# A change to a kernel

A Trainium2 kernel in Tile for eight cores. Each change is traced through the code before it is run; then its result is given, and at the end why.

## The inputs

From the reference program:

~~~python
kernel_name = 'mk_adaln_d1_jaxref_r8_296332'
~~~

The reference program's inputs, by name, type and shape, before any split over the cores:

~~~text
L0_attn_x: bfloat16 [16, 256, 128]
L0_attn_W: bfloat16 [128, 384]
L0_attn_b: bfloat16 [384]
L0_ffn_gamma_light: bfloat16 [128]
L0_ffn_wq_light: bfloat16 [128, 512]
L0_ffn_wkv_light: bfloat16 [128, 1024]
L0_ffn_wo_light: bfloat16 [512, 128]
L0_ffn_q_routing_token: bfloat16 [128]
L0_ffn_kv_routing_token: bfloat16 [128]
L0_ffn_gamma_heavy: bfloat16 [128]
L0_ffn_wq_heavy: bfloat16 [128, 512]
L0_ffn_wkv_heavy: bfloat16 [1024, 128]
L0_ffn_wo_heavy: bfloat16 [512, 128]
L0_c: bfloat16 [16, 128]
L0_wmod: bfloat16 [128, 768]
~~~

## The kernel

This version passes the check below. Parts that the changes do not touch are left out, as marked.

~~~python
import math
import random
import numpy as np
import concourse.bass as bass
from concourse import mybir
F32 = mybir.dt.float32
BF = mybir.dt.bfloat16
ALU = mybir.AluOpType
AF = mybir.ActivationFunctionType
EN = mybir.EngineType
SH = ("core_a", "core_b", "hbm")
LN2 = math.log(2.0)
KF = 144.0
# ... lines 14 to 20 stand in the diff
    def __init__(self, buf, idx, chain=()):
        self.buf, self.idx, self.chain = buf, idx, chain
    def __getitem__(self, idx):
        return View(self.buf, self.idx, self.chain + (("__getitem__", (idx,), {}),))
# ... lines 25 to 28 left out
    def get(self):
        v = self.buf.tile[self.idx]
        for name, a, k in self.chain:
            v = getattr(v, name)(*a, **k)
        return v
    def mask(self):
        idx = self.idx if isinstance(self.idx, tuple) else (self.idx,)
        p = idx[0]
        if isinstance(p, slice) and p.start is not None and p.stop is not None and p.start % 64 == 0 and p.stop % 64 == 0:
            p = slice(p.start // 64, p.stop // 64)
        else:
            p = slice(None)
        m = np.zeros(self.buf.mshape, bool)
        m[(p,) + idx[1:]] = True
        return m.reshape(-1)
class Buf:
    def __init__(self, name, shape, dt, ring=None, tile=None, ready=0.0):
        self.name, self.shape, self.dt, self.ring, self.tile, self.ready = name, shape, dt, ring, tile, ready
        self.mshape = (2,) + tuple(shape[1:])
        self.acc = []
        self.psum = ring is not None
# ... lines 50 to 60 stand in the diff
            def __getattr__(self, meth):
                return lambda *a, **k: rec.record([(name, meth, a, k)])
        return E()
    def __enter__(self):
        self.cur = []
        return self
    def __exit__(self, *exc):
        calls, self.cur = self.cur, None
        self.add([("tensor", sum(self.cost("tensor", c) for c in calls), calls)], calls)
    def flex(self, *alts):
        self.add([(a[0], self.cost(a[0], a), [a]) for a in alts], [alts[0]])
    def record(self, call):
        if self.cur is not None:
            self.cur += call
        else:
            e = call[0][0]
            self.add([(e, self.cost(e, call[0]), call)], call)
# ... lines 78 to 84 stand in the diff
        return out, vs
    def cost(self, eng, call):
        out, ins = self.views(call)
        m = out.mask()
        full = m.reshape(2, -1).any(0).sum()
        n = float(full)
# ... lines 91 to 121 stand in the diff
                op.bufs.append(buf)
            for o, om, ow in buf.acc:
                if o is not op and (w or ow or (buf.psum and o.opts[0][0] != opts[0][0])) and (buf.psum and not (w or ow) or (m & om).any()):
                    op.deps.add(o)
        for a in acc:
            a[0].acc.append((op, a[1], a[2]))
        for d in op.deps:
            d.succ.append(op)
        self.ops.append(op)
    LAT = {"tensor": 110.0, "vector": 120.0, "scalar": 150.0, "gpsimd": 150.0}
    def levels(self):
# ... lines 133 to 141 stand in the diff
            for b in op.bufs:
                if b.ring:
                    touch[b] = touch.get(b, 0) + 1
        done = {b: 0.0 for b in touch}
        slots = {r: [None] * k for r, (_, k) in self.rings.items()}
        has = set()
        free = {"tensor": 0.0, "vector": 0.0, "scalar": 0.0, "gpsimd": 0.0}
        ready = [op for op in self.ops if not left[op]]
        start, end, eng = {}, {}, {}
# ... lines 151 to 174 stand in the diff
            order.append(op)
            for b in op.bufs:
                if b.ring:
                    if b not in has:
                        sl = slots[b.ring]
# ... lines 180 to 184 left out
            for q in op.succ:
                base[q] = max(base[q], s + c + self.LAT[e])
                left[q] -= 1
                if not left[q]:
# ... lines 189 to 202 stand in the diff
        pos = {op: i for i, op in enumerate(order)}
        last = 0.0
        for op in sorted(order, key=lambda o: (start[o], pos[o])):
            e = eng[op]
            if e == "tensor":
# ... lines 208 to 222 stand in the diff
    with tc.sbuf_pool(name="sb", bufs=1) as sb, \
            tc.psum_pool(name="psa", bufs=2) as psa, \
            tc.psum_pool(name="psm", bufs=3) as psm, \
            tc.psum_pool(name="psn", bufs=1) as psn:
        rec = Recorder(nc, {"a": (psa, 2), "m": (psm, 3)})
        V, S, G, T = nc.vector, nc.scalar, nc.gpsimd, nc.tensor
        D = nc.sync.dma_start
        uid = [0]
        def st(name, shape, dt=F32, ready=0.0):
            return Buf(name, shape, dt, tile=sb.tile(shape, dt, name=name), ready=ready)
        def ring(r, shape, dt=F32):
            uid[0] += 1
            return Buf("%s%d" % (r, uid[0]), list(shape), dt, ring=r)
        def pa(name, shape=(128, 2, 512), dt=F32):
            return ring("a", shape, dt)
        def pm(name, shape=(128, 512), dt=F32):
            return ring("m", shape, dt)
        S.preload_act_table_set("natural_log_exp_and_others")
        xb = [st("xb%d" % b, [128, 2, 128], BF, 2700.0 + 700 * b) for b in range(2)]
# ... lines 242 to 245 left out
        W = st("W", [128, 384], BF, 4900.0)
# ... lines 247 to 252 left out
        D(out=crow.tile[:], in_=ins["L0_c"][:])
        D(out=xb[0].tile[:], in_=xr[:, 0:2, :])
        D(out=xb[1].tile[:], in_=xr[:, 2:4, :])
        D(out=wmod.tile[:], in_=ins["L0_wmod"][:])
        D(out=brow.tile[:], in_=ins["L0_attn_b"][:].rearrange("(t d) -> t d", t=3))
        D(out=W.tile[:], in_=ins["L0_attn_W"][:])
        D(out=rows2.tile[0:1, :], in_=ins["L0_ffn_gamma_light"][:].unsqueeze(0))
        D(out=rows2.tile[1:2, :], in_=ins["L0_ffn_gamma_heavy"][:].unsqueeze(0))
        D(out=rows2.tile[2:3, :], in_=ins["L0_ffn_q_routing_token"][:].unsqueeze(0))
        D(out=wl.tile[:, 0:512], in_=ins["L0_ffn_wq_light"][:])
        D(out=wl.tile[:, 512:1536], in_=ins["L0_ffn_wkv_light"][:])
        D(out=wkvh.tile[:], in_=ins["L0_ffn_wkv_heavy"][:].rearrange("(h p) d -> p h d", p=128))
        D(out=wqh.tile[:], in_=ins["L0_ffn_wq_heavy"][:])
        D(out=wol.tile[:], in_=ins["L0_ffn_wo_light"][:].rearrange("(k p) d -> p k d", p=128))
        D(out=woh.tile[:], in_=ins["L0_ffn_wo_heavy"][:].rearrange("(k p) d -> p k d", p=128))
        def select(t, n, cmp, fill, cm=1, step=-1):
            G.affine_select(out=t, in_=t, compare_op=cmp, fill=fill, base=0, pattern=[[step, n]], channel_multiplier=cm)
        idb = st("idb", [128, 128], BF, 1550.0)
        G.memset(idb.tile[:], 1.0)
        select(idb.tile[:], 128, ALU.is_equal, 0.0)
        eps = st("eps", [128, 1], F32, 1400.0)
        V.memset(eps.tile[:], 1e-5)
        ones = st("ones", [128, 128], BF, 1400.0)
# ... lines 276 to 291 stand in the diff
        V.memset(vv.tile[:, :, :, :, 64:65], 1.0)
# ... lines 293 to 303 stand in the diff
        silu = st("silu", [128, 2], BF)
        mod = st("mod", [128, 6, 2])
        mod1 = st("mod1", [128, 2, 2])
        xn = st("xn", [128, 4, 128], BF)
        h1T = st("h1T", [128, 2, 256], BF)
        bvb = st("bvb", [128, 128], BF)
        gsg = st("gsg", [128, 2, 2])
        gab = st("gab", [128, 2, 2])
        gate = st("gate", [128, 2, 2])
        dg = st("dg", [128, 2, 2, 128], BF)
        Wv = st("Wv", [128, 2, 128], BF)
        gbb = st("gbb", [128, 2, 128])
        qk = st("qk", [128, 2, 2, 256], BF)
        P1 = st("P1", [128, 2, 384], BF)
        x1 = st("x1", [128, 4, 128])
        R1 = st("R1", [128, 4])
        z = st("z", [128, 4, 128])
        h2 = st("h2", [128, 512])
        sq = st("sq", [128, 512], BF)
        xh = st("xh", [128, 512], BF)
        rnb = st("rnb", [128, 512])
        wlg = st("wlg", [128, 1536], BF)
        wqg = st("wqg", [128, 512], BF)
        wh = st("wh", [128, 2, 512], BF)
        wo = st("wo", [128, 2, 2, 4, 128], BF)
# ... lines 329 to 335 stand in the diff
        S.activation(sg[:, :], cols[:, 0:2], AF.Exp, scale=-1.0)
        V.tensor_scalar(sg[:, :], sg[:, :], 1.0, None, op0=ALU.add)
        V.reciprocal(sg[:, :], sg[:, :])
        V.tensor_mul(silu[:, :], sg[:, :], cols[:, 0:2])
# ... lines 340 to 358 left out
        def norm(l, dst, src, b):
            for c in range(2):
                i = 2 * b + c
                V.tensor_scalar(dst[:, i, :], src[b][:, c, :] if l == 0 else src[:, i, :], mv[:, l, i, 0:1], rs[:, l, i:i + 1],
                                op0=ALU.subtract, op1=ALU.mult)
        def tpose(l, b):
            tp = pm("tp", [128, 256], F32 if l else BF)
            with rec:
# ... lines 367 to 411 stand in the diff
                T.matmul(o1[:, 1, :], P1[:, b, 128:256], v1[:, 2 * b, :], start=True, stop=False)
                T.matmul(o1[:, 1, :], P1[:, b, 256:384], v1[:, 2 * b + 1, :], start=False, stop=True)
            V.reciprocal(R1[:, 2 * b:2 * b + 2], o1[:, :, 128])
# ... lines 415 to 419 left out
            tp = tpose(1, b)
            sl = slice(b * 256, (b + 1) * 256)
            S.activation(sq[:, sl], tp[:, :], AF.Square, scale=mod1[:, 1, b:b + 1], bias=mod[:, 3, b:b + 1])
            V.tensor_scalar(h2[:, sl], tp[:, :], mod1[:, 1, b:b + 1], mod[:, 3, b:b + 1], op0=ALU.mult, op1=ALU.add)
            ssb = pm("ssb", [128, 256])
            T.matmul(ssb[:, :], ones[:, :], sq[:, sl], start=True, stop=True)
# ... lines 426 to 431 stand in the diff
        rT3 = pm("rT3", [128, 4], BF)
        T.transpose(rT3[:, 0:3], rows2[:, :], idb[0:3, 0:3])
        V.tensor_copy(cols[:, 5:8], rT3[:, 0:3])
# ... lines 435 to 437 left out
        for i in range(2):
            kvp = pa("kvp", [128, 4, 128], BF)
            with rec:
                for h in range(4):
                    T.transpose(kvp[:, h, :], wkvh[:, 4 * i + h, :], idb[:, :])
            S.activation(wh[:, :, i * 256:(i + 1) * 256].rearrange("p kv (h d) -> p kv h d", h=4),
                         kvp[:, :, :].rearrange("p h (kv d) -> p kv h d", kv=2), AF.Copy, scale=cols[:, 6:7])
# ... lines 445 to 524 stand in the diff
        kT = st("kT", [128, 2, 4, 512], BF)
        qT = st("qT", [128, 2, 4, 512], BF)
        acc = st("acc", [128, 4, 128])
        res = st("res", [128, 4, 128], BF)
        PL = st("PL", [128, 4, 2, 4, 128], BF)
        PH = st("PH", [128, 2, 2, 8, 256], BF)
        RR = st("RR", [128, 2, 4, 2, 4])
        on = st("on", [128, 2, 4, 2, 4, 64], BF)
        oT = st("oT", [128, 2, 4, 4, 128], BF)
        def wcol(w, lo, n):
            buf, o = w
# ... lines 536 to 553 stand in the diff
                for n in range(2):
                    T.matmul(p[:, n, :], xh[:, (c + n) * 128:(c + n + 1) * 128], wcol(WV[i], 0, 512), start=True, stop=True)
            evac(vv[:, i, c:c + 2, :, 0:64], p[:, :, :].rearrange("p n (h d) -> p n h d", h=8))
        def light_scores(w):
            sc = pa("sc")
            tk = slice(w * 128, (w + 1) * 128)
            with rec:
                for j in range(4):
                    for hf in range(2):
                        ps = slice(hf * 64, hf * 64 + 64)
                        T.matmul(sc[:, hf, j * 128:(j + 1) * 128], kT[ps, 0, j, tk], qT[ps, 0, j, tk], start=True, stop=True)
            S.activation(PL[:, w].rearrange("p a b c -> p a (b c)"), sc[:, :, :], AF.Exp, scale=0.125)
        def heavy_scores(b, jp, kc):
            qs = slice(b * 256, (b + 1) * 256)
            tk = slice(b * 256 + kc * 128, b * 256 + kc * 128 + 128)
            sc = pa("sc")
            with rec:
                for jj in range(2):
                    j = 2 * jp + jj
                    for hf in range(2):
                        ps = slice(hf * 64, hf * 64 + 64)
                        T.matmul(sc[:, hf, jj * 256:(jj + 1) * 256], kT[ps, 1, j, tk], qT[ps, 1, j, qs], start=True, stop=True)
            S.activation(PH[:, b, kc, 4 * jp:4 * jp + 4, :].rearrange("p (jj hf) q -> p hf jj q", hf=2),
                         sc[:, :, :].rearrange("p hf (jj q) -> p hf jj q", jj=2), AF.Exp, scale=0.125)
# ... lines 578 to 586 left out
        def out_chunk(i, c):
# ... lines 588 to 594 left out
            with rec:
                for k in range(4):
                    T.matmul(y[:, :], oT[:, i, c, k, :], wo[:, i, b, k, :], start=k == 0, stop=k == 3)
            if i == 0:
# ... lines 599 to 604 stand in the diff
            out_chunk(0, w)
        def heavy_av(c):
            b, qh = c // 2, c % 2
# ... lines 608 to 651 stand in the diff
~~~

## The check

Each version is built for the chip and then run in the instruction-level simulator with its race detector on. The run must end, and the outputs must be finite and agree with the reference within bounds. A version can fail by a data race, a semaphore race, a deadlock, NaN or inf, wrong values, a read of memory that it has not written, or a refusal by the build. The simulator fills memory that was never written with NaN and refuses most reads of bytes that still belong to an earlier tile. Tile gives a tile its slot at its first write; tiles of one tag take their slots in the order in which the code first writes them, while other ready work may be reordered; a deadlock over slots is found when the kernel is built. The race detector takes semaphore waits and drains, with what follows from them, as order. Queue order serves between TensorE's matmuls and transposes, except in the row-tile case below; on another engine it does not order a compute instruction's write after an earlier compute instruction's read, whatever the distance. It also counts as data races, when nothing orders them, two engines on one PSUM bank and 32-partition quadrant, reads included; two matmuls from different row tiles of one tiling mode into one bank and quadrant; and two Pool instructions in which different Q7 cores both read or both write the same 16 partitions, the cores being counted from each operand's start partition. A wait on an engine's compute instruction covers its earlier compute instructions. Most reads of SBUF or PSUM bytes last written under another tensor's name are refused, padding included.

## Change 1, to the kernel above

~~~diff
--- before.py
+++ after.py
@@ -14,7 +14,8 @@
 NT = 50
 SOLVES = 6
 OFF, CLAMP = 40.0, 87.0
-TRIES = [(w, 0, 0.0) for w in (0.0, 0.02, 0.05, 0.1, 0.2, 0.4, 0.8)]
+FILL = 0.75
+TRIES = [(w, b, win, s, n) for w in (1.0, 2.0) for b in (0.0, 1000.0) for win in (10.0, 50.0) for s, n in ((0, 0.0), (1, 1000.0), (2, 1000.0), (3, 3000.0), (4, 3000.0))]
 def input_shard_spec():
     return {"L0_attn_x": (SH, None, None), "L0_c": (SH, None)}
 class View:
@@ -50,11 +51,11 @@
     def __getitem__(self, idx):
         return View(self, idx)
 class Op:
-    __slots__ = ("n", "opts", "calls", "deps", "succ", "bufs", "ready", "bl", "start", "end", "eng")
+    __slots__ = ("n", "opts", "calls", "deps", "succ", "bufs", "ready", "bl", "part")
 class Recorder:
     def __init__(self, nc, rings):
         self.nc, self.rings = nc, rings
-        self.ops, self.cur = [], None
+        self.ops, self.cur, self.part, self.last, self.direct = [], None, 1, [], False
     def engine(self, name):
         rec = self
         class E:
@@ -78,7 +79,7 @@
     @staticmethod
     def views(call):
         _, meth, a, k = call
-        vs = [v for v in a if isinstance(v, View)] + [v for n, v in k.items() if isinstance(v, View) and n != "out"]
+        vs = [v for v in a if isinstance(v, View)] + [v for n, v in k.items() if isinstance(v, View) and n not in ("out", "accum_out")]
         out = k.get("out")
         if out is None:
             out, vs = vs[0], vs[1:]
@@ -91,31 +92,49 @@
         aps = sum(v.idx != slice(None) and v.buf.shape != out.buf.shape and not v.chain and v.mask().reshape(2, -1).any(0).sum() == 1 for v in ins)
         if eng == "tensor":
             f32 = ins[0].buf.dt == F32 or ins[1].buf.dt == F32
-            return max(60.0, (2.2 if f32 else 0.55) * n)
+            half = 0.5 if ins[0].mask().reshape(2, -1).any(1).sum() == 1 and ins[0].buf.shape[0] == 128 else 1.0
+            return max(264.0 if f32 else 40.0, (2.1 if f32 else 0.52) * n * half)
         if eng == "scalar":
             return 60 + 0.833 * n + 93 * aps
         if eng == "vector":
+            if call[1] == "tensor_tensor_scan":
+                return 190.0
             if call[1] == "bn_stats":
                 return 202.0
-            half = any(v.buf.psum and v.buf.dt == BF for v in ins) and aps == 0
-            return 66 + (0.52 if half else 1.04) * n + 60 * aps
+            ps = [v.buf.dt for v in ins if v.buf.psum]
+            fast = BF in ps or not ps and out.buf.dt == BF and all(v.buf.dt == BF for v in ins if v.mask().reshape(2, -1).any(0).sum() > 1)
+            return 66 + (0.52 if fast else 1.04) * n + (60 if ps else 28) * aps
         if call[1] == "affine_select":
             return 240.0
         if call[1] == "tensor_copy":
-            return 60 + 0.96 * n
-        if call[1] == "tensor_mul":
-            return 2.2 * n
-        return 60 + n if call[3].get("op0") == ALU.mult else 5.4 * n
+            return 123 + 0.84 * n
+        if call[1] in ("tensor_mul", "tensor_sub"):
+            return 137 + 1.9 * n
+        return 232 + 0.84 * n if call[3].get("op0") == ALU.mult else 5.4 * n
+    def do(self, bufs, calls):
+        for b in bufs:
+            if b.ring and b.tile is None:
+                pool, _ = self.rings[b.ring]
+                b.tile = pool.tile(list(b.shape), b.dt, name=b.name, tag=b.ring)
+        for en, meth, a, k in calls:
+            f = getattr(getattr(self.nc, en), meth)
+            f(*[v.get() if isinstance(v, View) else v for v in a],
+              **{n: v.get() if isinstance(v, View) else v for n, v in k.items()})
     def add(self, opts, calls):
+        if self.direct:
+            self.do([v.buf for c in calls for v in c[2] + tuple(c[3].values()) if isinstance(v, View)], opts[0][2])
+            return
         op = Op()
         op.n, op.opts, op.calls, op.deps, op.succ, op.bufs = len(self.ops), opts, calls, set(), [], []
-        op.ready = 0.0
+        op.ready, op.part = 0.0, self.part
         acc = []
         for c in calls:
             out, ins = self.views(c)
             for v in ins:
                 acc.append((v.buf, v.mask(), False))
-            acc.append((out.buf, out.mask(), True))
+            for v in (out, c[3].get("accum_out")):
+                if v is not None:
+                    acc.append((v.buf, v.mask(), True))
         for buf, m, w in acc:
             op.ready = max(op.ready, buf.ready)
             if buf not in op.bufs:
@@ -133,9 +152,11 @@
         for op in reversed(self.ops):
             c, e = op.opts[0][1], op.opts[0][0]
             op.bl = c + max((self.LAT[e] + s.bl for s in op.succ), default=0.0)
-    def simulate(self, w, seed, noise):
+    def simulate(self, w, boost, win, seed, noise):
         rnd = random.Random(seed)
-        pr = {op: op.bl * w + rnd.random() * noise for op in self.ops}
+        pr = {op: op.bl * w - op.n * 10.0 + rnd.random() * noise + (0.0 if op.part else boost) for op in self.ops}
+        return self.run(pr, win)
+    def run(self, pr, win):
         left = {op: len(op.deps) for op in self.ops}
         touch = {}
         for op in self.ops:
@@ -151,24 +172,21 @@
         base = {op: op.ready for op in self.ops}
         order = []
         while ready:
-            best = None
+            avail = {r: min(0.0 if o is None else (done[o] + 100.0 if touch[o] == 0 else 1e9) for o in sl) for r, sl in slots.items()}
+            cand = []
             for op in ready:
                 t = base[op]
                 for b in op.bufs:
                     if b.ring and b not in has:
-                        t = max(t, min(0.0 if o is None else (done[o] + 100.0 if touch[o] == 0 else 1e9) for o in slots[b.ring]))
+                        t = max(t, avail[b.ring])
                 if t >= 1e9:
                     continue
-                for e, c, _ in op.opts:
-                    s = max(t, free[e])
-                    key = s + (c if len(op.opts) > 1 else op.opts[0][1]) * 0.0 - pr[op]
-                    if len(op.opts) > 1:
-                        key += 0.001 * (s + c)
-                    if best is None or key < best[0]:
-                        best = (key, op, e, s, c)
-            if best is None:
+                e, c, _ = min(op.opts, key=lambda o: max(t, free[o[0]]) + o[1])
+                cand.append((max(t, free[e]), op, e, c))
+            if not cand:
                 return None
-            _, op, e, s, c = best
+            lim = min(x[0] for x in cand) + win
+            s, op, e, c = max((x for x in cand if x[0] <= lim), key=lambda x: pr[x[1]])
             ready.remove(op)
             start[op], end[op], eng[op] = s, s + c, e
             free[e] = s + c
@@ -189,14 +207,17 @@
                     ready.append(q)
         if len(order) < len(self.ops):
             return None
-        return max(end.values()), order, start, end, eng
+        t = 0.0
+        for f in sorted(end[o] for o in self.last):
+            t = max(t, f + 3400.0) + 1456.0
+        return t, order, start, end, eng
     def best(self, tries):
         self.levels()
         r = None
-        for w, seed, noise in tries:
-            q = self.simulate(w, seed, noise)
+        for t in tries:
+            q = self.simulate(*t)
             if q and (r is None or q[0] < r[0]):
-                r = q + ((w, seed, noise),)
+                r = q + (t,)
         return r
     def issue(self, plan, filler=None):
         _, order, start, end, eng, _ = plan
@@ -208,15 +229,7 @@
                 if filler:
                     filler(last, start[op])
                 last = end[op]
-            for b in op.bufs:
-                if b.ring and b.tile is None:
-                    pool, _ = self.rings[b.ring]
-                    b.tile = pool.tile(list(b.shape), b.dt, name=b.name, tag=b.ring)
-            calls = next(c for x, _, c in op.opts if x == e)
-            for en, meth, a, k in calls:
-                f = getattr(getattr(self.nc, en), meth)
-                f(*[v.get() if isinstance(v, View) else v for v in a],
-                  **{n: v.get() if isinstance(v, View) else v for n, v in k.items()})
+            self.do(op.bufs, next(c for x, _, c in op.opts if x == e))
 def kernel(tc, ins, outs):
     nc = tc.nc
     out = outs[0]
@@ -276,16 +289,14 @@
         V.memset(ones.tile[:], 1.0)
         mneg = st("mneg", [128, 3, 128], BF, 2000.0)
         V.memset(mneg.tile[:], 0.0)
-        select(mneg.tile[:, 0, :], 128, ALU.is_ge, -30000.0, cm=-1, step=1)
-        select(mneg.tile[:, 2, :], 128, ALU.is_ge, -30000.0, cm=-1, step=1)
+        select(mneg.tile[:, 0, :], 128, ALU.is_ge, -1e30, cm=-1, step=1)
+        select(mneg.tile[:, 2, :], 128, ALU.is_ge, -1e30, cm=-1, step=1)
         idf = st("idf", [128, 128], F32, 2300.0)
         G.tensor_copy(idf.tile[:], idb.tile[:])
         rbias = st("rbias", [128, 1], F32, 1400.0)
         V.memset(rbias.tile[:], 0.5 * math.log(128.0) + 15 * LN2)
         v1 = st("v1", [128, 4, 129], BF, 1400.0)
         V.memset(v1.tile[:, :, 128:129], 1.0)
-        kinv = st("kinv", [128, 128], F32, 1400.0)
-        V.memset(kinv.tile[:], 1.0 / KF)
         tri = st("tri", [128, 128], BF, 1400.0)
         V.memset(tri.tile[:], 1.0)
         vv = st("vv", [128, 2, 4, 8, 65], BF, 1400.0)
@@ -293,11 +304,6 @@
         U0 = (256.0 / KF) * math.exp(OFF)
         xt = st("xt", [128, 2, NT], F32, 1400.0)
         V.memset(xt.tile[:], U0)
-        mt = st("mt", [128, 2, 2, NT], F32, 1400.0)
-        V.memset(mt.tile[:, 0], U0 * KF / 128.0)
-        V.memset(mt.tile[:, 1], 0.0)
-        sat = st("sat", [128, 2, 2, NT], BF, 1400.0)
-        V.memset(sat.tile[:], 0.0)
         V, S, G, T = (rec.engine(n) for n in ("vector", "scalar", "gpsimd", "tensor"))
         cols = st("cols", [128, 8])
         sg = st("sg", [128, 2])
@@ -329,7 +335,7 @@
         bst = st("bst", [128, 2, 4, 6])
         mv = st("mv", [128, 2, 4, 2])
         rs = st("rs", [128, 2, 4])
-        nb = Buf("nb", [128, 512], F32, tile=psn.tile([128, 512], F32, name="nb", tag="n"))
+        warm = psn.tile([128, 512], F32, name="warm", tag="n")
         rT = pm("rT", [128, 8], BF)
         T.transpose(rT[:, 0:2], crow[:, :], idb[0:2, 0:2])
         V.tensor_copy(cols[:, 0:2], rT[:, 0:2])
@@ -367,45 +373,39 @@
                 for c in range(2):
                     T.transpose(tp[:, c * 128:(c + 1) * 128], (z if l else xn)[:, 2 * b + c, :], (idf if l else idb)[:, :])
             return tp
+        nmr = st("nmr", [128, 2])
         for b in range(2):
+            rec.part = b
             bn(0, xb, b)
-            norm(0, xn, xb, b)
+            if b == 0:
+                norm(0, xn, xb, b)
+            else:
+                V.scalar_tensor_tensor(nmr[:, :], mv[:, 0, 2:4, 0], -1.0, rs[:, 0, 2:4], op0=ALU.mult, op1=ALU.mult)
+                for c in range(2):
+                    a = (xn[:, 2 + c, :], xb[1][:, c, :], rs[:, 0, 2 + c:3 + c], nmr[:, c:c + 1]), dict(op0=ALU.mult, op1=ALU.add)
+                    rec.flex(("vector", "tensor_scalar") + a, ("gpsimd", "tensor_scalar") + a)
         for b in range(2):
+            rec.part = b
             tp = tpose(0, b)
             if b == 0:
                 V.tensor_scalar(h1T[:, b, :], tp[:, :], mod1[:, 0, b:b + 1], mod[:, 0, b:b + 1], op0=ALU.mult, op1=ALU.add)
             else:
                 S.activation(h1T[:, b, :], tp[:, :], AF.Identity, scale=mod1[:, 0, b:b + 1], bias=mod[:, 0, b:b + 1])
+        rec.part = 0
         rT2 = pm("rT2", [128, 4], BF)
         T.transpose(rT2[:, 0:3], brow[:, :], idb[0:3, 0:3])
         V.tensor_copy(cols[:, 2:5], rT2[:, 0:3])
-        V.tensor_copy(bvb[:, :], cols[:, 4:5].broadcast_to([128, 128]))
-        for b in range(2):
-            V.tensor_scalar(dg[:, 0, b, :], idb[:, :], gate[:, 0, b:b + 1], None, op0=ALU.mult)
-            G.tensor_scalar(dg[:, 1, b, :], idb[:, :], gate[:, 1, b:b + 1], 1.0, op0=ALU.mult, op1=ALU.mult)
+        a = (bvb[:, :], cols[:, 4:5].broadcast_to([128, 128])), {}
+        rec.flex(("vector", "tensor_copy") + a, ("gpsimd", "tensor_copy") + a)
+        for i in range(2):
+            for b in range(2):
+                a = (dg[:, i, b, :], idb[:, :], gate[:, i, b:b + 1], 1.0), dict(op0=ALU.mult, op1=ALU.mult)
+                rec.flex(("vector", "tensor_scalar") + a, ("gpsimd", "tensor_scalar") + a)
         gps = pm("gps", [128, 256])
         T.matmul(gps[:, :], ones[:, :], dg[:, 0].rearrange("p b d -> p (b d)"), start=True, stop=True)
         for b in range(2):
             V.tensor_mul(Wv[:, b, :], gps[:, b * 128:(b + 1) * 128], W[:, 256:384])
-        for b in range(2):
-            pq = pm("pq", [128, 256]), pm("pk", [128, 256])
-            for i in range(2):
-                T.matmul(pq[i][:, :], W[:, i * 128:(i + 1) * 128], h1T[:, b, :], start=True, stop=True)
-            V.tensor_scalar(qk[:, b, 1, :], pq[1][:, :], cols[:, 3:4], None, op0=ALU.add)
-            S.activation(qk[:, b, 0, :], pq[0][:, :], AF.Identity, bias=cols[:, 2:3])
-            sc = pa("sc1", [128, 384])
-            with rec:
-                T.matmul(sc[:, :], idb[:, :], mneg[:, :, :].rearrange("p a b -> p (a b)"), start=True, stop=False)
-                T.matmul(sc[:, 0:256], qk[:, b, 1, 0:128], qk[:, b, 0, :], start=False, stop=False)
-                T.matmul(sc[:, 256:384], qk[:, b, 1, 128:256], qk[:, b, 0, 128:256], start=False, stop=True)
-            S.activation(P1[:, b, :], sc[:, :], AF.Exp, scale=128 ** -0.5)
-            pv = pm("pv", [128, 2, 128])
-            with rec:
-                for c in range(2):
-                    T.matmul(pv[:, c, :], bvb[:, :], dg[:, 0, b, :], start=True, stop=False)
-                    T.matmul(pv[:, c, :], h1T[:, b, c * 128:(c + 1) * 128], Wv[:, b, :], start=False, stop=True)
-            rec.flex(("vector", "tensor_copy", (v1[:, 2 * b:2 * b + 2, 0:128], pv[:, :, :]), {}),
-                     ("scalar", "copy", (v1[:, 2 * b:2 * b + 2, 0:128], pv[:, :, :]), {}))
+        def after_scores(b):
             o1 = pa("o1", [128, 2, 129])
             with rec:
                 T.matmul(o1[:, 0, :], P1[:, b, 0:128], v1[:, 2 * b, :], start=True, stop=True)
@@ -426,6 +426,28 @@
             S.activation(rnb[:, sl], ssb[:, :], AF.Ln, scale=float(2 ** 30))
             S.activation(rnb[:, sl], rnb[:, sl], AF.Exp, scale=-0.5, bias=rbias[:, :])
             V.scalar_tensor_tensor(xh[:, sl], rnb[:, sl], 1e12 * math.sqrt(128.0), h2[:, sl], op0=ALU.min, op1=ALU.mult)
+        for b in range(2):
+            rec.part = b
+            pq = pm("pq", [128, 256]), pm("pk", [128, 256])
+            for i in range(2):
+                T.matmul(pq[i][:, :], W[:, i * 128:(i + 1) * 128], h1T[:, b, :], start=True, stop=True)
+            V.tensor_scalar(qk[:, b, 1, :], pq[1][:, :], cols[:, 3:4], None, op0=ALU.add)
+            S.activation(qk[:, b, 0, :], pq[0][:, :], AF.Identity, bias=cols[:, 2:3])
+            sc = pa("sc1", [128, 384])
+            with rec:
+                T.matmul(sc[:, :], idb[:, :], mneg[:, :, :].rearrange("p a b -> p (a b)"), start=True, stop=False)
+                T.matmul(sc[:, 0:256], qk[:, b, 1, 0:128], qk[:, b, 0, :], start=False, stop=False)
+                T.matmul(sc[:, 256:384], qk[:, b, 1, 128:256], qk[:, b, 0, 128:256], start=False, stop=True)
+            S.activation(P1[:, b, :], sc[:, :], AF.Exp, scale=128 ** -0.5)
+            pv = pm("pv", [128, 2, 128])
+            with rec:
+                for c in range(2):
+                    T.matmul(pv[:, c, :], bvb[:, :], dg[:, 0, b, :], start=True, stop=False)
+                    T.matmul(pv[:, c, :], h1T[:, b, c * 128:(c + 1) * 128], Wv[:, b, :], start=False, stop=True)
+            rec.flex(("vector", "tensor_copy", (v1[:, 2 * b:2 * b + 2, 0:128], pv[:, :, :]), {}),
+                     ("scalar", "copy", (v1[:, 2 * b:2 * b + 2, 0:128], pv[:, :, :]), {}))
+            after_scores(b)
+        rec.part = 1
         gps1 = pm("gps1", [128, 256])
         T.matmul(gps1[:, :], ones[:, :], dg[:, 1].rearrange("p b d -> p (b d)"), start=True, stop=True)
         S.copy(gbb[:, :, :], gps1[:, :].rearrange("p (b d) -> p b d", b=2))
@@ -445,80 +467,113 @@
         for i, w in enumerate((wol, woh)):
             for b in range(2):
                 G.tensor_mul(wo[:, i, b], w[:, :, :], gbb[:, b, :].unsqueeze(1).broadcast_to([128, 4, 128]))
+        M1 = NT - 1
+        NG = 384
+        good = st("good", [128, NG], BF, 1400.0)
+        nc.vector.memset(good.tile[:], 1.0)
+        def between(lo, hi, v, a, b):
+            n = v.mask().reshape(2, -1).any(0).sum()
+            for o, x, op in ((lo, a, ALU.is_ge), (hi, b, ALU.is_le)):
+                G.tensor_scalar(good[:, o:o + n], v, x, 1.0, op0=op, op1=ALU.mult)
+        between(0, 4, R1[:, 0:4], 1e-30, 1e25)
         scol = st("scol", [128, 4])
         E4 = st("E4", [128, 2, 2])
-        scp = nb[:, 200:204]
-        with rec:
-            for c in range(4):
-                T.matmul(nb[:, 200 + c:201 + c], h2[:, c * 128:(c + 1) * 128], cols[:, 7:8], start=True, stop=True)
-        V.tensor_scalar(E4[:, :, :].rearrange("p a b -> p (a b)"), scp, OFF, CLAMP, op0=ALU.add, op1=ALU.min)
-        S.activation(E4[:, :, :], E4[:, :, :], AF.Exp)
-        V.tensor_copy(scol[:, :], scp)
-        M1 = NT - 1
-        at = st("at", [128, 2, NT])
-        def nw(i):
-            return nb[:, i * 2 * NT:(i + 1) * 2 * NT]
-        for _ in range(SOLVES):
-            V.tensor_tensor(sat[:, :, :, 1:NT], E4[:, :, :].rearrange("p b h -> p h b").unsqueeze(3).broadcast_to([128, 2, 2, M1]),
-                            xt[:, :, 0:M1].unsqueeze(1).broadcast_to([128, 2, 2, M1]), op=ALU.is_ge)
+        Es = st("Es", [128, 2, 2, 2], BF)
+        at = st("at", [128, 2, M1])
+        below = st("below", [128, 2, 2, M1], BF)
+        def scores(b):
+            scp = pm("scp", [128, 2])
             with rec:
                 for h in range(2):
-                    T.matmul(nw(0), ones[:, :], sat[:, h].rearrange("p b n -> p (b n)"), start=h == 0, stop=h == 1)
-            for h in range(2):
-                for b in range(2):
-                    V.tensor_scalar(mt[:, h, b, 1:NT], xt[:, b, 0:M1], E4[:, b, h:h + 1], E4[:, b, h:h + 1], op0=ALU.is_gt, op1=ALU.mult)
-            with rec:
-                for h in range(2):
-                    T.matmul(nw(1), kinv[:, :], mt[:, h].rearrange("p b n -> p (b n)"), start=h == 0, stop=h == 1)
-            V.tensor_scalar(at[:, :, :].rearrange("p b n -> p (b n)"), nw(0), 1.0 / KF, None, op0=ALU.mult)
-            V.tensor_tensor_scan(xt[:, :, :].rearrange("p b n -> p (b n)"), at[:, :, :].rearrange("p b n -> p (b n)"),
-                                 nw(1), 0.0, op0=ALU.mult, op1=ALU.add)
-        srp = pm("srp")
+                    c = 2 * b + h
+                    T.matmul(scp[:, h:h + 1], h2[:, c * 128:(c + 1) * 128], cols[:, 7:8], start=True, stop=True)
+            V.tensor_copy(scol[:, 2 * b:2 * b + 2], scp[:, :])
+            return scp
+        above = st("above", [128, 2, 2, M1], BF)
+        def newton(b):
+            scp = scores(b)
+            V.tensor_scalar(E4[:, b, :], scp[:, :], OFF, CLAMP, op0=ALU.add, op1=ALU.min)
+            S.activation(E4[:, b, :], E4[:, b, :], AF.Exp)
+            V.tensor_scalar(Es[:, 0, b, :], E4[:, b, :], 1.0 / KF, None, op0=ALU.mult)
+            V.scalar_tensor_tensor(Es[:, 1, b, :], E4[:, b, :], 1.0 / KF, Es[:, 0, b, :], op0=ALU.mult, op1=ALU.subtract)
+            xbc = xt[:, b, 0:M1].unsqueeze(1).broadcast_to([128, 2, M1])
+            ebc = E4[:, b, :].unsqueeze(2).broadcast_to([128, 2, M1])
+            for _ in range(SOLVES):
+                V.tensor_tensor(below[:, b], xbc, ebc, op=ALU.is_gt)
+                nw = pm("nw", [128, 2, M1])
+                with rec:
+                    for h in range(2):
+                        T.matmul(nw[:, 0, :], ones[:, :], below[:, b, h, :], start=h == 0, stop=h == 1)
+                    for h in range(2):
+                        for i in range(2):
+                            T.matmul(nw[:, 1, :], Es[:, i, b, h:h + 1].broadcast_to([128, 128]), below[:, b, h, :],
+                                     start=h + i == 0, stop=h + i == 2)
+                V.tensor_scalar(at[:, b, :], nw[:, 0, :], -1.0 / KF, 256.0 / KF, op0=ALU.mult, op1=ALU.add)
+                V.tensor_tensor_scan(xt[:, b, 1:NT], at[:, b, :], nw[:, 1, :], U0, op0=ALU.mult, op1=ALU.add)
+            V.tensor_tensor(above[:, b], xbc, ebc, op=ALU.is_gt)
+        for b in range(2):
+            rec.part = b
+            newton(b)
+        ab = above[:, :, :, :].rearrange("p b h n -> p (b h n)")
+        G.tensor_sub(ab, ab, below[:, :, :, :].rearrange("p b h n -> p (b h n)"))
+        G.tensor_mul(ab, ab, ab)
+        G.tensor_scalar(good[:, 136:332], ab, -1.0, 1.0, op0=ALU.mult, op1=ALU.add)
         scb = st("scb", [128, 4, 128])
-        G.tensor_copy(scb[:, :, :], scol[:, :].unsqueeze(2).broadcast_to([128, 4, 128]))
-        with rec:
-            for c in range(4):
-                T.transpose(srp[:, c * 128:(c + 1) * 128], scb[:, c, :], idf[:, :])
         srow = st("srow", [128, 512])
-        rec.flex(("scalar", "copy", (srow[:, :], srp[:, :]), {}), ("vector", "tensor_copy", (srow[:, :], srp[:, :]), {}))
+        def score_rows():
+            srp = pm("srp")
+            G.tensor_copy(scb[:, :, :], scol[:, :].unsqueeze(2).broadcast_to([128, 4, 128]))
+            with rec:
+                for c in range(4):
+                    T.transpose(srp[:, c * 128:(c + 1) * 128], scb[:, c, :], idf[:, :])
+            rec.flex(("scalar", "copy", (srow[:, :], srp[:, :]), {}), ("vector", "tensor_copy", (srow[:, :], srp[:, :]), {}))
         gt = st("gt", [128, 4, 256], BF)
         eq = st("eq", [128, 4, 128], BF)
-        for c in range(4):
-            b, hh = c // 2, c % 2
-            base = b * 256
-            sc = scol[:, c:c + 1]
-            dgr = srow[:, base + hh * 128: base + hh * 128 + 128]
-            ot = srow[:, base + (1 - hh) * 128: base + (1 - hh) * 128 + 128]
-            G.tensor_scalar(gt[:, c, (1 - hh) * 128:(1 - hh) * 128 + 128], ot, sc, 1.0,
-                            op0=ALU.is_le if hh == 0 else ALU.is_lt, op1=ALU.mult)
-            G.tensor_scalar(gt[:, c, hh * 128:hh * 128 + 128], dgr, sc, 1.0, op0=ALU.is_lt, op1=ALU.mult)
-            G.tensor_scalar(eq[:, c, :], dgr, sc, 1.0, op0=ALU.is_equal, op1=ALU.mult)
-            G.affine_select(out=eq[:, c, :], in_=eq[:, c, :], compare_op=ALU.is_gt, fill=0.0, base=0,
-                            pattern=[[1, 128]], channel_multiplier=-1)
+        sel = st("sel", [128, 2, 2])
+        def ranks():
+            for c in range(4):
+                b, hh = c // 2, c % 2
+                base = b * 256
+                sc = scol[:, c:c + 1]
+                dgr = srow[:, base + hh * 128: base + hh * 128 + 128]
+                ot = srow[:, base + (1 - hh) * 128: base + (1 - hh) * 128 + 128]
+                G.tensor_scalar(gt[:, c, (1 - hh) * 128:(1 - hh) * 128 + 128], ot, sc, 1.0,
+                                op0=ALU.is_le if hh == 0 else ALU.is_lt, op1=ALU.mult)
+                G.tensor_scalar(gt[:, c, hh * 128:hh * 128 + 128], dgr, sc, 1.0, op0=ALU.is_lt, op1=ALU.mult)
+                G.tensor_scalar(eq[:, c, :], dgr, sc, 1.0, op0=ALU.is_equal, op1=ALU.mult)
+                G.affine_select(out=eq[:, c, :], in_=eq[:, c, :], compare_op=ALU.is_gt, fill=0.0, base=0,
+                                pattern=[[1, 128]], channel_multiplier=-1)
+            rk = pm("rk", [128, 4])
+            with rec:
+                for b in range(2):
+                    for ih in range(2):
+                        c = 2 * b + ih
+                        o = rk[:, c:c + 1]
+                        for jh in range(2):
+                            T.matmul(o, gt[:, 2 * b + jh, ih * 128:(ih + 1) * 128], ones[:, 0:1], start=jh == 0, stop=False)
+                        T.matmul(o, eq[:, c, :], ones[:, 0:1], start=False, stop=True)
+            V.tensor_scalar(sel[:, :, :].rearrange("p a b -> p (a b)"), rk[:, :], 127.5, None, op0=ALU.is_lt)
+        score_rows()
+        ranks()
         G.affine_select(out=tri[:, :], in_=tri[:, :], compare_op=ALU.is_ge, fill=0.0, base=0, pattern=[[1, 128]], channel_multiplier=-1)
-        sel = st("sel", [128, 2, 2])
-        with rec:
-            for b in range(2):
-                for ih in range(2):
-                    c = 2 * b + ih
-                    o = nb[:, 204 + c:205 + c]
-                    for jh in range(2):
-                        T.matmul(o, gt[:, 2 * b + jh, ih * 128:(ih + 1) * 128], ones[:, 0:1], start=jh == 0, stop=False)
-                    T.matmul(o, eq[:, c, :], ones[:, 0:1], start=False, stop=True)
-        V.tensor_scalar(sel[:, :, :].rearrange("p a b -> p (a b)"), nb[:, 204:208], 127.5, None, op0=ALU.is_lt)
+        pr = pm("pr", [128, 6])
         sat4 = st("sat4", [128, 2, 2], BF)
         V.tensor_tensor(sat4[:, :, :], E4[:, :, :], xt[:, :, M1:NT].broadcast_to([128, 2, 2]), op=ALU.is_ge)
         with rec:
-            T.matmul(nb[:, 208:210], tri[:, :], sat4[:, :, 0], start=True, stop=True)
-            T.matmul(nb[:, 210:212], tri[:, :], sat4[:, :, 1], start=True, stop=False)
-            T.matmul(nb[:, 210:212], ones[:, :], sat4[:, :, 0], start=False, stop=True)
-            T.matmul(nb[:, 212:214], ones[:, :], sat4[:, :, 0], start=True, stop=False)
-            T.matmul(nb[:, 212:214], ones[:, :], sat4[:, :, 1], start=False, stop=True)
+            T.matmul(pr[:, 0:2], tri[:, :], sat4[:, :, 0], start=True, stop=True)
+            T.matmul(pr[:, 2:4], tri[:, :], sat4[:, :, 1], start=True, stop=False)
+            T.matmul(pr[:, 2:4], ones[:, :], sat4[:, :, 0], start=False, stop=True)
+            T.matmul(pr[:, 4:6], ones[:, :], sat4[:, :, 0], start=True, stop=False)
+            T.matmul(pr[:, 4:6], ones[:, :], sat4[:, :, 1], start=False, stop=True)
         asel = st("asel", [128, 2, 2])
-        V.scalar_tensor_tensor(asel[:, :, :], nb[:, 208:212].rearrange("p (h b) -> p b h", h=2), 128.5, sat4[:, :, :], op0=ALU.is_lt, op1=ALU.mult)
+        V.scalar_tensor_tensor(asel[:, :, :], pr[:, 0:4].rearrange("p (h b) -> p b h", h=2), 128.5, sat4[:, :, :], op0=ALU.is_lt, op1=ALU.mult)
         many = st("many", [128, 2, 2], mybir.dt.uint8)
-        V.tensor_scalar(many[:, :, :], nb[:, 212:214].unsqueeze(2).broadcast_to([128, 2, 2]), 127.5, None, op0=ALU.is_gt)
+        V.tensor_scalar(many[:, :, :], pr[:, 4:6].unsqueeze(2).broadcast_to([128, 2, 2]), 127.5, None, op0=ALU.is_gt)
         V.copy_predicated(sel[:, :, :], many[:, :, :], asel[:, :, :])
+        fine = st("fine", [128, 2, 2])
+        V.scalar_tensor_tensor(fine[:, :, :], xt[:, :, M1:NT].broadcast_to([128, 2, 2]), 1e-30, E4[:, :, :], op0=ALU.mult, op1=ALU.is_le)
+        V.scalar_tensor_tensor(good[:, 332:336].rearrange("p (a b) -> p a b", a=2), sel[:, :, :], 0.5, fine[:, :, :], op0=ALU.is_lt, op1=ALU.max)
+        V.tensor_scalar(good[:, 336:338], xt[:, :, M1], 1e-25, None, op0=ALU.is_ge)
         WQ = ((wlg, 0), (wqg, 0))
         WK = ((wlg, 512), (wh, 0))
         WV = ((wlg, 1024), (wh, 1))
@@ -536,18 +591,13 @@
             return buf[:, o, lo:lo + n] if buf is wh else buf[:, o + lo:o + lo + n]
         def evac(dst, src):
             rec.flex(("scalar", "copy", (dst, src), {}), ("vector", "tensor_copy", (dst, src), {}))
-        def proj(dst, w, i, j):
-            for b in range(2):
-                p = pm("pp", [128, 256])
-                sl = slice(b * 256, (b + 1) * 256)
-                T.matmul(p[:, :], wcol(w[i], j * 128, 128), xh[:, sl], start=True, stop=True)
-                evac(dst[:, i, j, sl], p[:, :])
-        def proj2(dst, w, i, j):
-            p = pa("pp")
-            with rec:
-                for n in range(2):
-                    T.matmul(p[:, n, :], wcol(w[i], (j + n) * 128, 128), xh[:, :], start=True, stop=True)
-            evac(dst[:, i, j:j + 2, :], p[:, :, :])
+        def proj(dst, w, i, b):
+            p = pa("pp", [128, 4, 256])
+            sl = slice(b * 256, (b + 1) * 256)
+            with rec:
+                for j in range(4):
+                    T.matmul(p[:, j, :], wcol(w[i], j * 128, 128), xh[:, sl], start=True, stop=True)
+            evac(dst[:, i, :, sl], p[:, :, :])
         def projv2(i, c):
             p = pa("pp")
             with rec:
@@ -599,6 +649,7 @@
                 V.tensor_add(acc[:, c, :], y[:, :], x1[:, c, :])
             else:
                 V.scalar_tensor_tensor(res[:, c, :], y[:, :], sel[:, b, c % 2:c % 2 + 1], acc[:, c, :], op0=ALU.mult, op1=ALU.add)
+                rec.last.append(rec.ops[-1])
         def light_av(w):
             for g in range(2):
                 av_group(0, w, g, lambda h: [(PL[:, w, h % 2, h // 2, :], vv[:, 0, w, h, :])])
@@ -608,44 +659,148 @@
             for g in range(2):
                 av_group(1, c, g, lambda h: [(PH[:, b, kc, h, qh * 128:(qh + 1) * 128], vv[:, 1, 2 * b + kc, h, :]) for kc in range(2)])
             out_chunk(1, c)
-        for j in (0, 2):
-            proj2(kT, WK, 0, j)
-            proj2(qT, WQ, 0, j)
-        light_scores(0)
-        light_scores(1)
-        projv2(0, 0)
-        light_scores(2)
-        light_scores(3)
-        light_av(0)
-        light_av(1)
-        projv2(0, 2)
-        proj2(kT, WK, 1, 0)
-        proj2(qT, WQ, 1, 0)
-        light_av(2)
-        light_av(3)
-        heavy_scores(0, 0, 0)
-        heavy_scores(0, 0, 1)
-        projv2(1, 0)
-        proj2(kT, WK, 1, 2)
-        proj2(qT, WQ, 1, 2)
-        heavy_scores(0, 1, 0)
-        heavy_scores(0, 1, 1)
-        heavy_av(0)
-        heavy_av(1)
-        projv2(1, 2)
-        for jp in range(2):
-            for kc in range(2):
-                heavy_scores(1, jp, kc)
-        heavy_av(2)
-        heavy_av(3)
+        def feed_forward(light_scores, heavy_scores):
+            for b in range(2):
+                rec.part = b
+                proj(kT, WK, 0, b)
+                proj(qT, WQ, 0, b)
+                light_scores(2 * b)
+                light_scores(2 * b + 1)
+                projv2(0, 2 * b)
+                proj(kT, WK, 1, b)
+                proj(qT, WQ, 1, b)
+                light_av(2 * b)
+                light_av(2 * b + 1)
+                projv2(1, 2 * b)
+                for jp in range(2):
+                    for kc in range(2):
+                        heavy_scores(b, jp, kc)
+                heavy_av(2 * b)
+                heavy_av(2 * b + 1)
+                if not rec.direct:
+                    between(8 + 16 * b, 72 + 16 * b, RR[:, 0, 2 * b:2 * b + 2].rearrange("p c g h -> p (c g h)"), 1e-30, 1e25)
+                    between(40 + 16 * b, 104 + 16 * b, RR[:, 1, 2 * b:2 * b + 2].rearrange("p c g h -> p (c g h)"), 1e-30, 1e25)
+        feed_forward(light_scores, heavy_scores)
+        bad = st("bad", [1, 4])
+        tot = st("tot", [1, 1])
+        junk = st("junk", [1, 64])
+        cnt = pm("cnt", [1, 64])
+        with rec:
+            for i in range(NG // 64):
+                T.matmul(cnt[:, :], ones[:, 0:1], good[:, i * 64:(i + 1) * 64], start=i == 0, stop=i == NG // 64 - 1)
+        V.tensor_scalar(junk[:, :], cnt[:, :], 1.0, 0.0, op0=ALU.mult, op1=ALU.add, accum_out=tot[:, :])
+        V.tensor_scalar(bad[:, :], tot[:, :].broadcast_to([1, 4]), 128.0 * NG - 0.5, None, op0=ALU.is_lt)
+        def filler(a, b):
+            for _ in range(int((b - max(a, 300.0)) * (0.97 / 107.0 if a < 5000.0 else FILL / 66.0))):
+                nc.tensor.matmul(warm[:, 0:128], ones.tile[:], ones.tile[:], start=True, stop=True)
         plan = rec.best(TRIES)
         with tc.manual_schedule(engines={EN.PE, EN.DVE, EN.Activation, EN.Pool}):
-            rec.issue(plan)
+            rec.issue(plan, filler)
         every = sb.tile([128, 8, 4, 128], BF, name="every")
+        bads = sb.tile([1, 8, 4], F32, name="bads")
         orr = out[:].flatten_outer_dims().rearrange("(r c p) d -> p c r d", r=8, p=128)
-        with tc.collective(replica_groups=[list(range(8))], shared_outs=[every[:]], sems=4) as cc:
-            for c in range(4):
+        seq = [c for _, c in sorted((plan[3][rec.last[c]], c) for c in range(4))]
+        GROUPS = [list(range(8))]
+        with tc.collective(replica_groups=GROUPS, shared_outs=[every[:], bads[:]], sems=5) as cc:
+            for n, c in enumerate(seq):
+                if n == 3:
+                    cc.remote_dma_broadcast_einops(bads[:], bad.tile[:], remote_sem=cc.sems[4], repeat="R p f -> S p R f")
                 cc.remote_dma_broadcast_einops(every[:, :, c, :], res.tile[:, c, :], remote_sem=cc.sems[c], repeat="R p f -> S p R f")
-            for c in range(4):
+            for n, c in enumerate(seq):
+                if n == 3:
+                    cc.wait_inc(cc.sems[4], 16, acquire=[bads[:]])
                 cc.wait_inc(cc.sems[c], 16, acquire=[every[:, :, c, :]])
                 D(out=orr[:, c], in_=every[:, :, c, :])
+        worst = sb.tile([1, 1], F32, name="worst")
+        again = sb.tile([1, 1], mybir.dt.int32, name="again")
+        nc.vector.tensor_reduce(out=worst[:], in_=bads[:].rearrange("p r f -> p (r f)"), op=ALU.max, axis=mybir.AxisListType.X)
+        nc.vector.tensor_copy(again[:], worst[:])
+        rv = nc.values_load(again[0:1, 0:1], min_val=0, max_val=1)
+        rec.direct = True
+        PS = st("PS", [128, 4, 256], BF)
+        SM = st("SM", [128, 4])
+        L1 = st("L1", [128, 256])
+        Pq = st("Pq", [128, 256], BF)
+        a2 = st("a2", [128, 2])
+        lse = st("lse", [128, 2])
+        ww = st("ww", [128, 2, 256])
+        tt = st("tt", [128, 2, 256])
+        jk = st("jk", [128, 256])
+        X = mybir.AxisListType.X
+        def safe_attn1(b):
+            G.memset(P1[:, b, :], 0.0)
+            for qc in range(2):
+                n = (qc + 1) * 128
+                sc = pa("sc1", [128, 256])
+                T.matmul(sc[:, 0:n], qk[:, b, 0, qc * 128:(qc + 1) * 128], qk[:, b, 1, 0:n], start=True, stop=True)
+                V.tensor_scalar(L1[:, 0:n], sc[:, 0:n], 128 ** -0.5, None, op0=ALU.mult)
+                G.affine_select(out=L1[:, n - 128:n], in_=L1[:, n - 128:n], compare_op=ALU.is_ge, fill=-9e15, base=0,
+                                pattern=[[-1, 128]], channel_multiplier=1)
+                V.tensor_reduce(out=SM[:, 0:1], in_=L1[:, 0:n], op=ALU.max, axis=X)
+                V.tensor_scalar(SM[:, 1:2], SM[:, 0:1], -1.0, None, op0=ALU.mult)
+                S.activation(Pq[:, 0:n], L1[:, 0:n], AF.Exp, bias=SM[:, 1:2])
+                tp = pm("tps", [128, 256], BF)
+                for k in range(qc + 1):
+                    T.transpose(tp[:, k * 128:(k + 1) * 128], Pq[:, k * 128:(k + 1) * 128], idb[:, :])
+                V.tensor_copy(P1[:, b, qc * 128:qc * 128 + n], tp[:, 0:n])
+        def safe_router():
+            for b in range(2):
+                scores(b)
+            score_rows()
+            sv = srow[:, :].rearrange("p (b n) -> p b n", b=2)
+            V.tensor_copy(ww[:, :, :], sv)
+            for i in range(NT):
+                V.tensor_tensor(tt[:, :, :], sv, ww[:, :, :], op=ALU.subtract)
+                V.tensor_reduce(out=lse[:, :], in_=tt[:, :, :], op=ALU.max, axis=X)
+                V.tensor_scalar(SM[:, 0:2], lse[:, :], -1.0, None, op0=ALU.mult)
+                for b in range(2):
+                    S.activation(jk[:, :], tt[:, b, :], AF.Exp, bias=SM[:, b:b + 1], accum_out=a2[:, b:b + 1])
+                S.activation(a2[:, :], a2[:, :], AF.Ln)
+                V.scalar_tensor_tensor(a2[:, :], a2[:, :], -1.0, lse[:, :], op0=ALU.mult, op1=ALU.subtract)
+                V.tensor_scalar(a2[:, :], a2[:, :], math.log(KF), None, op0=ALU.add)
+                for b in range(2):
+                    V.tensor_scalar(ww[:, b, :], sv[:, b, :], a2[:, b:b + 1], 0.0, op0=ALU.add, op1=ALU.max)
+            for b in range(2):
+                for v, n in ((srow[:, b * 256:(b + 1) * 256], 256), (scol[:, 2 * b:2 * b + 2], 2)):
+                    V.tensor_scalar(v, v, a2[:, b:b + 1], 0.0, op0=ALU.add, op1=ALU.min)
+            S.activation(srow[:, :], srow[:, :], AF.Exp)
+            S.activation(scol[:, :], scol[:, :], AF.Exp)
+            ranks()
+        def safe_probs(sc, nh, n, put):
+            V.tensor_reduce(out=SM[:, 0:nh], in_=sc[:, :, :], op=ALU.max, axis=X)
+            V.tensor_scalar(SM[:, 0:nh], SM[:, 0:nh], -0.125, None, op0=ALU.mult)
+            for h in range(nh):
+                S.activation(PS[:, h, 0:n], sc[:, h, :], AF.Exp, scale=0.125, bias=SM[:, h:h + 1])
+                for k in range(n // 128):
+                    tp = pm("tps", [128, 128], BF)
+                    T.transpose(tp[:, :], PS[:, h, k * 128:(k + 1) * 128], idb[:, :])
+                    V.tensor_copy(put(h, k), tp[:, :])
+        def safe_light(w):
+            tk = slice(w * 128, (w + 1) * 128)
+            for hf in range(2):
+                ps = slice(hf * 64, hf * 64 + 64)
+                sc = pa("sc", [128, 4, 128])
+                for j in range(4):
+                    T.matmul(sc[:, j, :], qT[ps, 0, j, tk], kT[ps, 0, j, tk], start=True, stop=True)
+                safe_probs(sc, 4, 128, lambda h, k: PL[:, w, hf, h, :])
+        def safe_heavy(b, jp, kc):
+            tk = slice(b * 256 + kc * 128, b * 256 + kc * 128 + 128)
+            ks = slice(b * 256, (b + 1) * 256)
+            for hf in range(2):
+                ps = slice(hf * 64, hf * 64 + 64)
+                sc = pa("sc", [128, 2, 256])
+                for jj in range(2):
+                    T.matmul(sc[:, jj, :], qT[ps, 1, 2 * jp + jj, tk], kT[ps, 1, 2 * jp + jj, ks], start=True, stop=True)
+                safe_probs(sc, 2, 256, lambda h, k: PH[:, b, k, 4 * jp + 2 * h + hf, kc * 128:(kc + 1) * 128])
+        with tc.If(rv > 0):
+            for b in range(2):
+                safe_attn1(b)
+                after_scores(b)
+            safe_router()
+            feed_forward(safe_light, safe_heavy)
+            with tc.collective(replica_groups=GROUPS, shared_outs=[every[:]], sems=1) as cc:
+                cc.remote_dma_broadcast_einops(every[:].rearrange("p r c d -> p r (c d)"), res.tile[:].rearrange("p c d -> p (c d)"),
+                                               remote_sem=cc.sems[0], repeat="R p f -> S p R f")
+                cc.wait_inc(cc.sems[0], 16, acquire=[every[:]])
+                for c in range(4):
+                    D(out=orr[:, c], in_=every[:, :, c, :])
~~~

### Trace

1. Hunks in order.
 - TRIES becomes 5-tuples; `FILL` is new.
 - `Op` loses `start/end/eng` and gains `part`; `Recorder` gains `part`, `last`, `direct`.
 - `views` leaves out `accum_out`; the cost figures change; `do` is split out of `issue`; `add` has a direct path and records `accum_out` as a write.
 - `simulate`/`run` choose by a window; the objective uses `rec.last`.
 - mneg becomes -1e30; kinv, mt, sat and nb go; psn now holds `warm`.
 - norm for b=1 uses `nmr`; dg and bvb may run on Pool; `after_scores` is a function.
 - New SBUF: good, Es, below, above, fine, bad, tot, junk. New "m" tiles: scp, nw, rk, pr, cnt. `proj` uses an "a" tile [128,4,256].
 - The tail adds `bads`, a fifth semaphore, `values_load`, and an If with a safe path and a second collective.

2. Planner plumbing. `run` returns `t, order, start, end, eng` and `best` appends `(t,)`, so `issue` still unpacks six and `plan[3]` is `end`. `rec.last` gets one op per `out_chunk(1, c)`, and `feed_forward` calls heavy_av for 0, 1, 2, 3, so `rec.last[c]` is chunk c. The later appends in direct mode come after `seq` is computed. Nothing printed reads the dropped slots of `Op`.

3. Can the planned order deadlock over slots? A candidate that needs a ring slot gets `done[o] + 100` only where `touch[o] == 0`, else 1e9, and is then skipped. A stuck plan returns None, and twenty priority settings are tried. Tiles get their slot in issue order through `do`, so the build sees the simulated order. Lines 180-184, which choose the slot, are left out.

4. PSUM space. `proj` takes 4·256·4 = 4096 bytes, two banks, the same as `pa`'s default [128,2,512]. Two "a" slots make 4 banks, three "m" slots make 3, `warm` makes 1: 8 of 8. Each matmul writes 256 fp32: j=0,1 in the first bank, j=2,3 in the second, none crossing.

5. Accumulation groups in `nw` (2·49·4 = 392 bytes, one bank). Row 0: h=0 start, h=1 stop. Row 1: (h,i) = (0,0) start, (0,1), (1,0), (1,1) stop. The second start clears the bank's bits, but row 0's group is closed by then and its data stays, since the Trainium skill's PSUM page says `first_mm` clears bits and not data. In `pr` and `rk` the groups also run one after another. `cnt` has one group of six, i=0 start and i=5 stop.

6. Is the recurrence the same? Before, `at` = count(E ≥ x)/144 and the added term was the sum of E over x > E, over 144. Now `at` = -count(x > E)/144 + 256/144, the same count, and the sum is two bf16 parts, `Es0` and `E/144 - Es0`. The old element 0 was U0 through mt; now the scan starts at `xt[:, b, 1:NT]` with initial U0, and xt[...,0] keeps its memset U0. Trip 1 uses all-U0 xt, trip 6 gives the final xt. The largest E is e^87 ≈ 6e37; 256 of them over 144 is about 1.1e38, inside fp32. The scan takes one PSUM input, `nw[:, 1, :]`, and `at` from SBUF, which is legal.

7. Does a broadcast stationary operand work? `Es[:, i, b, h:h + 1].broadcast_to([128, 128])` has column step 0, inside the range given for fast weight load. out[m,n] = sum over p of Es[p]·below[p,n], the wanted sum on all partitions. Both operands are bf16.

8. The mask: bf16 -1e30 times identity gives -1e30 plus finite zeros; adding scores leaves about -1e30, scaled -8.8e28, and Exp gives 0. No inf arises.

9. `nmr` = -mean·rs, then x·rs + nmr equals (x - mean)·rs. Pool's alternatives touch only SBUF: xn, xb, rs, nmr, idb, gate, dg, bvb, cols. `G.tensor_sub` and `G.tensor_mul` run on above/below, also SBUF.

10. Who writes `good` before `cnt` reads it? `nc.vector.memset(good.tile[:], 1.0)` fills all 384 columns outside the plan. Then 0-8 come from R1; light RR 8-40 and 72-104; heavy RR 40-72 and 104-136; 136-332 is 196 = 2·2·49; 332-336 and 336-338 follow. No overlap, every entry 0 or 1. The full total is 128·384 = 49152, exact in fp32, against a threshold of 49151.5. The RR writers sit in left-out lines of av_group; the passing code already has that buffer.

11. Is `tot` ordered? `add` now lists `accum_out` as a write, so `bad` depends on it in the plan, and Tile supplies the semaphore. With op1=add the accumulator is a sum, in fp32.

12. PSUM collisions: `scp` is read twice by VectorE, `pr` by VectorE, `cnt` by VectorE, after their matmuls. `warm` is TensorE only, in its own bank. Light scores put each 64-row half into its own bank, unchanged.

13. Removed nb: scp, nw, rk and pr each have a writer under their new name before the first read. `sel` is allocated before `ranks`, and the copy_predicated and the later read in `good` keep program order through recorded deps.

14. Collective. `bads` [1,8,4] receives one 16-byte row from each core with the same pattern `R p f -> S p R f`, on its own `cc.sems[4]`. Sends and waits walk `seq`, with the flag before the fourth chunk on both sides. `wait_inc(cc.sems[4], 16, acquire=[bads[:]])` precedes the tensor_reduce. Could a one-partition transfer count fewer than 16? The Trainium skill's DMA page says that the issuer posts the missing 16 - k for HWDGE and all sixteen engines post for SWDGE; it does not say how a broadcast collective counts. The line resembles the other waits.

15. The branch. Every core reduces the same eight rows, so all take the same side and none waits alone in the second collective. For ordinary inputs the flags hold if six solves leave `below` equal to `above`. If taken, `safe_light` uses a fresh `pa` tile per half, so row tiles stay in separate banks; its temporaries are written before they are read. `every` is rewritten by peers while this core's output DMA could still read it; that rests on the collective's ready signal for shared_outs, not printed.

16. SBUF growth: ww and tt are 2 KiB each, PS 2 KiB, L1 and jk 1 KiB each, the rest small. The large buffers (PH 16 KiB, kT and qT 8 each, PL 8, every 8, vv, on and oT about 8 each) remain far from 208 KiB.

17. Weighing: no fault certain on any schedule was found. The riskiest new access is the read of `bads` after the small broadcast, closed by its own semaphore and acquire. Residual risk lies in a build refusal of a collective inside If or of the accumulating tensor_scalar. The forecast is a pass.

Verdict before the run: it passes the check (chance of passing: 75 in 100).

### Result

The version passed the check.

## Why change 1 passed

A near version read memory that it had not written, or went out of bounds:

~~~text
concourse.bass_interp.WorkerFailure: Worker process crashed during simulation: 1 (exit code 1), 3 (exit code 1), 4 (exit code 1), 5 (exit code 1), 6 (exit code 1), 7 (exit code 1), 8 (exit code 1)
Worker 1 raised RuntimeError: Attempt to read data for sbuf tensor tot_220 (id: 85) accessed memory that's uninitialized
(The other workers' errors are in this exception's `raised`, and on stderr.)
~~~

From that version to this one:

~~~diff
--- before.py
+++ after.py
@@ -80,5 +80,5 @@
     def views(call):
         _, meth, a, k = call
-        vs = [v for v in a if isinstance(v, View)] + [v for n, v in k.items() if isinstance(v, View) and n != "out"]
+        vs = [v for v in a if isinstance(v, View)] + [v for n, v in k.items() if isinstance(v, View) and n not in ("out", "accum_out")]
         out = k.get("out")
         if out is None:
@@ -133,5 +133,7 @@
             for v in ins:
                 acc.append((v.buf, v.mask(), False))
-            acc.append((out.buf, out.mask(), True))
+            for v in (out, c[3].get("accum_out")):
+                if v is not None:
+                    acc.append((v.buf, v.mask(), True))
         for buf, m, w in acc:
             op.ready = max(op.ready, buf.ready)
~~~

The deciding point is `accum_out=tot[:, :]` in `V.tensor_scalar(junk[:, :], cnt[:, :], ...)`, followed by the `bad` instruction that reads `tot`. The planner reorders from its own access lists, and Tile derives order from the sequence it is handed, so a missing edge there can become a real reordering. This rule comes from the code.

In the near version `views` kept `accum_out` among the inputs and `add` recorded only `out`, which is `junk`. `tot` then appeared as a read in both instructions. A dependency requires `w or ow` (PSUM has a further clause; `tot` is in SBUF), so none arose. The `bad` instruction had no other input tile and was free from the start. The message, "tot_220 ... accessed memory that's uninitialized", names no instruction, but the `bad` instruction is the only one in the code that reads `tot`, so `bad` was issued before the accumulation.

Here `views` excludes `accum_out`, and `for v in (out, c[3].get("accum_out")):` records it as a write. `bad` therefore depends on the accumulation and is issued after it, and Tile then orders the two. The version passed the check.

The flag transfer also holds: each of eight senders adds 2 to `cc.sems[4]`, making the 16 waited for, and the later read of `bads` waits through `acquire`.

On a chip. No chip run of this version is shown, and a pass in the simulator leaves that open.

The trace in hindsight. The forecast was right. Step 11 decided it, naming the recorded `accum_out` write; step 17 ranked `bads` as riskier.

Step 3, "twenty priority settings": 2·2·2·5 gives 40.

Step 15, "the flags hold if six solves leave `below` equal to `above`": that covers only columns 136-332; the R1, RR, `fine` and `xt` tests must hold too.

Step 14's open count is settled: eight pushes of 2 make 16. The build doubts of step 17, a collective inside If and the accumulating `tensor_scalar`, are settled by the pass. Whether the `tc.If` arm executed is not printed, so step 15's rewrite of `every` stays open. Steps 3 and 10 rested partly on left-out lines.

To carry over. When a kernel reorders instructions with its own dependency recorder, check that each newly used output operand, such as `accum_out`, is recorded as a write before a later instruction reads it.
